# Moving the 160-edge tail block (products on PE, add on DVE) from before the main loop to after it

A Trainium2 kernel in raw Bass, reviewed for correctness before it was run.

## The reference

~~~python
import numpy as np
import jax
import jax.numpy as jnp
def _softmax(x, axis=-1):
    return jax.nn.softmax(x, axis=axis)
def _gelu(x):
    return jax.nn.gelu(x, approximate=True)
def _silu(x):
    return jax.nn.silu(x)
def _sigmoid(x):
    return jax.nn.sigmoid(x)
def _layernorm(x, axis=-1, eps=1e-05):
    m = jnp.mean(x, axis=axis, keepdims=True)
    v = jnp.var(x, axis=axis, keepdims=True)
    return (x - m) / jnp.sqrt(v + eps)
def _scatter_add(tgt, idx, src, axis=0):
    return tgt.at[idx].add(src)
def _segment_sum(src, seg, n):
    return jax.ops.segment_sum(src, seg, n)
kernel_name = 'mk_gnn_preln_d1_gnn_r8_f1d2cb'
def setup_inputs(seed: int=0):
    np.random.seed(seed)
    _w = jnp.asarray
    def _rec_inputs():
        import jax
        import jax.numpy as jnp
        _gk = jax.random.key(seed)
        x = -0.000202 + 1 * jax.random.normal(jax.random.fold_in(_gk, 1), (6250, 128), jnp.float32)
        src = jax.random.randint(jax.random.fold_in(_gk, 2), (100000,), 0, 6250, jnp.int32)
        dst = jax.random.randint(jax.random.fold_in(_gk, 3), (100000,), 0, 6250, jnp.int32)
        _o = jnp.argsort(dst, stable=True)
        src = src[_o]
        dst = dst[_o]
        edge_attr_128 = -8.16379e-05 + 0.999858 * jax.random.normal(jax.random.fold_in(_gk, 12), (100000, 128), jnp.float32)
        return (x, src, dst, edge_attr_128)
    x, src, dst, edge_attr_128 = _rec_inputs()
    def _L0_gnn_setup():
        import jax, jax.numpy as jnp
        import numpy as np
        N_NODES = 6250
        N_EDGES = 100000
        NODE_DIM = 128
        EDGE_DIM = 128
        OUT_FEATS = 128
        key = jax.random.key(seed)
        k1, k2, k3, k4, k5, k6 = jax.random.split(key, 6)
        node_features = jax.random.normal(k1, (N_NODES, NODE_DIM), dtype=jnp.float32)
        edge_features = jax.random.normal(k2, (N_EDGES, EDGE_DIM), dtype=jnp.float32)
        src = jax.random.randint(k3, (N_EDGES,), 0, N_NODES, dtype=jnp.int32)
        dst = jax.random.randint(k4, (N_EDGES,), 0, N_NODES, dtype=jnp.int32)
        in_dim = 2 * NODE_DIM + EDGE_DIM
        W = jax.random.normal(k5, (OUT_FEATS, in_dim), dtype=jnp.float32) / np.sqrt(in_dim)
        b = jax.random.normal(k6, (OUT_FEATS,), dtype=jnp.float32) * 0.01
        return {'node_features': node_features, 'edge_features': edge_features, 'src': src, 'dst': dst, 'W': W, 'b': b}
    _L0_gnn_all = _L0_gnn_setup()
    _L0_gnn_in = {k: v for k, v in _L0_gnn_all.items() if k in ('W', 'b')}
    del _L0_gnn_all
    return {'x': x, 'src': src, 'dst': dst, 'edge_attr_128': edge_attr_128, 'L0_gnn_W': _L0_gnn_in['W'], 'L0_gnn_b': _L0_gnn_in['b']}
def reference(x, src, dst, edge_attr_128, L0_gnn_W, L0_gnn_b):
    import jax
    import jax.numpy as jnp
    def _L0_gnn_ref(node_features, edge_features, src, dst, W, b):
        import jax, jax.numpy as jnp
        import numpy as np
        N_NODES = 6250
        N_EDGES = 100000
        NODE_DIM = 128
        EDGE_DIM = 128
        OUT_FEATS = 128
        agg_src = jax.ops.segment_sum(node_features[src], dst, num_segments=N_NODES)
        agg_edge = jax.ops.segment_sum(edge_features, dst, num_segments=N_NODES)
        h = jnp.concatenate([node_features, agg_src, agg_edge], axis=1)
        h = h @ W.T + b
        return jax.nn.relu(h)
    h = jnp.maximum(_layernorm(x, axis=-1), 0.0)
    x = x + _L0_gnn_ref(h, edge_attr_128, src, dst, L0_gnn_W, L0_gnn_b)
    return x
_drawn_inputs = setup_inputs
def setup_inputs(seed=0):
    import zlib
    import numpy as np
    out = dict(_drawn_inputs(seed))
    spreads = {}
    factors = {'L0_gnn_b': 25.993}
    for name, (base, spread) in spreads.items():
        noise = np.random.default_rng([zlib.crc32(name.encode()), seed]).standard_normal(out[name].shape)
        drawn = base * np.exp(spread * noise) if base else spread * noise
        out[name] = jnp.asarray(drawn.astype(out[name].dtype))
    for name, factor in factors.items():
        out[name] = (out[name] * factor).astype(out[name].dtype)
    return out
~~~

## The kernel before

This version passed the check below.

Parts that the change does not touch are left out, as marked.

~~~python
from contextlib import ExitStack
import concourse.bass as bass
import concourse.mybir as mybir
FP32, BF16, FP16, I32 = mybir.dt.float32, mybir.dt.bfloat16, mybir.dt.float16, mybir.dt.int32
ALU = mybir.AluOpType
ACT = mybir.ActivationFunctionType
AX = mybir.AxisListType
ds = bass.ds
P = 128
N, E, F = 6250, 100000, 128
EPS = 1e-5
NT = -(-N // P)
NLAST = N - (NT - 1) * P
CHUNKS = [(0, 8), (8, 16), (16, 24), (24, 32), (32, 40), (40, 46), (46, NT)]
NCH = len(CHUNKS)
CH = max(t1 - t0 for t0, t1 in CHUNKS)
HI_DVE = (3, 4, 6)
J = 5
SUB = P * J
ROW = 2 * SUB
TPR = ROW // P
ROWS = E // ROW
TAIL0 = ROWS * ROW
TJ = 2
TP = (E - TAIL0) // TJ
ROWP = ROWS + 2
STEPS = 2
RPS = 3
GRPS = RPS - 1
SPS = 2 * RPS
RPB, SPB = STEPS * RPS, STEPS * SPS
GPB = STEPS * GRPS
GSLOTS = 2 * GRPS
BODIES = ROWS // RPB
assert ROWS == BODIES * RPB
CPB = STEPS * TPR
APS = SPS + TPR
WIN = 64
CW = 13
WMID, CMID = (WIN - 1) / 2, (CW - 1) / 2
HI = 50
HALF = HI // 2 * CW
PARTS = 3
SLOTS = 3
HOTS = SPS
HOTS_AHEAD = 4
SPLITS = 3
CHOTS = TPR
EARLY = 4
TURN = 4
assert TURN * BODIES >= NT and RPB % SLOTS == 0 and SPB % HOTS == 0
GW = 448
GWINS = -(-N // GW)
GP, GJ = 125, 5
GSTEPS = E // (GP * GJ)
GPARTS = [(v, min(v + 5, GWINS)) for v in range(0, GWINS, 5)]
assert 5 * GSTEPS * GJ * 16 < 2 ** 16
assert GSTEPS * GP * GJ == E
ACCW = max(GW * GWINS, N + WIN)
FB = 4
def gnn_program(nc, x, src, dst, edge, W, b, out):
    nc.disable_value_cache = True
    ctx = ExitStack()
    with ctx:
        def sb(name, shape, dt):
            return ctx.enter_context(nc.sbuf_tensor(name, shape, dt))
        def sem(name):
            return ctx.enter_context(nc.semaphore(name))
        h_dram = nc.dram_tensor("h_table", [N, PARTS * F], BF16, kind="Internal").ap()
        h = sb("h", [P, TURN * BODIES, F], FP32)
        acc = sb("acc", [P, 2, ACCW], FP32)
        parts = sb("parts", [P, NT, PARTS, F], BF16)
        staged = sb("staged", [P, TURN, F], FP32)
        counts_flat = sb("counts", [P, HI * TPR * CW], BF16)
        counts = counts_flat[:, :].rearrange("p (q t w) -> p q t w", t=TPR, w=CW)
        edge_rows = sb("edge_rows", [P, SLOTS, 2, J * F], FP32)
        gathered = sb("gathered", [P, GSLOTS, J, PARTS * F], BF16)
        gather_idx = sb("gather_idx", [P, GPB, 2, J], I32)
        hot = sb("hot", [P, HOTS, J, WIN], FP32)
        hot_bf = sb("hot_bf", [P, GSLOTS, J, WIN], BF16)
        hot_code = sb("hot_code", [P, CHOTS, 2 * HALF], BF16)
        hot_lo = sb("hot_lo", [P, CHOTS, P], BF16)
# ... lines 83 to 87 left out
        iota_h = sb("iota_h", [P, 2 * HALF], FP16)
        iota_f = sb("iota_f", [P, WIN], FP32)
        w_in = sb("w_in", [P, 3 * F], FP32)
        wt = sb("wt", [P, 3, F], FP32)
# ... lines 92 to 103 left out
        flag = sb("flag", [1, 1], I32)
        tail_dst = sb("tail_dst", [TP, TJ], I32)
        tail_first = sb("tail_first", [TP, 1], I32)
        tail_first_f = sb("tail_first_f", [TP, 1], FP32)
        tail_rel = sb("tail_rel", [TP, TJ], FP32)
        tail_idx = sb("tail_idx", [TP, TJ], I32)
        tail_hot = sb("tail_hot", [TP, TJ, WIN], FP32)
        tail_hot_bf = sb("tail_hot_bf", [TP, TJ, WIN], BF16)
        tail_edges = stats[0:TP, :, :].rearrange("p t k -> p (t k)")[:, 0:TJ * F]
        tail_rows = w_in[0:TP, :].bitcast(BF16).rearrange("p (j f) -> p j f", j=TJ)
        lent = counts_flat[:, :].bitcast(FP32)
        rel_sub = lent[0:ROWS, 0:ROW]
# ... lines 116 to 122 left out
        count_ps = ctx.enter_context(nc.psum_tensor("count_ps", [P, 4, 512], FP32))
        win_ps = ctx.enter_context(nc.psum_tensor("win_ps", [P, 2, 512], FP32))
        apply_ps = ctx.enter_context(nc.psum_tensor("apply_ps", [P, 512], FP32))
        turn_ps = ctx.enter_context(nc.psum_tensor("turn_ps", [P, 512], FP32))
# ... lines 127 to 145 left out
        chot_ready, counted, counts_ready = sem("chot_ready"), sem("counted"), sem("counts_ready")
        applied, acc_step = sem("applied"), sem("acc_step")
        gathers_begun = sem("gathers_begun")
        tail_in, tail_gathered, tail_hot_ready = sem("tail_in"), sem("tail_gathered"), sem("tail_hot_ready")
        tail_done, sums_ready = sem("tail_done"), sem("sums_ready")
        g_in = [sem(f"g_in{k}") for k in range(len(GPARTS))]
        g_rows = [sem(f"g_rows{k}") for k in range(len(GPARTS))]
# ... lines 153 to 179 left out
        def _(sp):
            for c in range(NCH):
# ... lines 182 to 184 left out
                else:
                    sp.dma_start(h[:, t0:NT - 1, :], x_tiles(x, t0, NT - 1)).then_inc(x_in[c], 16)
                    sp.wait_ge(zero_tail, 1)
                    sp.dma_start(h[0:NLAST, NT - 1, :], x[(NT - 1) * P:N, :]).then_inc(x_in[c], 16)
            sp.dma_start(tail_dst[:, :], dst[TAIL0:E].rearrange("(p j) -> p j", j=TJ)).then_inc(small_in, 16)
            sp.dma_start(tail_idx[:, :], src[TAIL0:E].rearrange("(p j) -> p j", j=TJ)).then_inc(small_in, 16)
            sp.dma_start(tail_first[:, :], dst[TAIL0:TAIL0 + 1].rearrange("(a n) -> a n", a=1).to_broadcast([TP, 1])).then_inc(small_in, 16)
            sp.dma_start(tile_base[:, :], dst[0:TAIL0].rearrange("(a s n) -> a s n", a=1, n=P)[:, :, 0],
                          allow_slow_non_contiguous=True).then_inc(small_in, 16)
            def load_indices(row, r):
                k = gathered_rows(r)[1]
                ids = src[ds(row * ROW, ROW)].rearrange("(b p j) -> p b j", b=2, j=J)
                sp.dma_start(gather_idx[:, k, :, :], ids).then_inc(idx_in[k], 16)
            ahead = [r for r in range(SLOTS) if gathered_rows(r)[0]]
# ... lines 199 to 207 left out
            sp.wait_ge(ids_t, 6)
            general = sp.value_load(flag[0:1, 0:1], min_val=0, max_val=1)
            with sp.If(general):
                def load(step, n, g_in):
                    e0 = sp.snap(step * (GP * GJ))
                    sp.wait_ge(g_step, n + 1)
                    sp.dma_start(g_edges, edge[ds(e0, GP * GJ), :].rearrange("(p j) f -> p (j f)", j=GJ)).then_inc(g_in, 16)
                    sp.dma_start(g_idx, src[ds(e0, GP * GJ)].rearrange("(p j) -> p j", j=GJ)).then_inc(g_in, 16)
                    sp.dma_start(g_dst_i, dst[ds(e0, GP * GJ)].rearrange("(p j) -> p j", j=GJ)).then_inc(g_in, 16)
                for k, (v0, v1) in enumerate(GPARTS):
                    with sp.Fori(v0, v1) as v:
                        with sp.Fori(0, GSTEPS) as step:
                            load(step, v * GSTEPS + step, g_in[k])
            with sp.Else():
                sp.dma_start(tail_edges[:, :], edge[TAIL0:E, :].rearrange("(p j) f -> p (j f)", j=TJ)).then_inc(tail_in, 16)
                with sp.Fori(0, BODIES) as i:
                    for r in range(RPB):
                        row = sp.snap(i * RPB + r)
                        sp.wait_ge(subs_done, i * SPB + 2 * (r - SLOTS + 1) + SPB)
                        rows = edge[ds(row * ROW, ROW), :].rearrange("(b p j) f -> p b (j f)", b=2, j=J)
                        sp.dma_start(edge_rows[:, r % SLOTS, :, :], rows).then_inc(edges_in[r % SLOTS], 16)
                        if gathered_rows((r + SLOTS) % RPB)[0]:
# ... lines 230 to 247 left out
        def _(pool):
            pool.memset(ident[:, :], 0.0).then_inc(eye, 1)
            pool.wait_ge(eye, 1)
            pool.affine_select(out=ident[:, :], in_=ident[:, :], compare_op=ALU.not_equal, fill=1.0, base=0,
                               pattern=[[-1, P]], channel_multiplier=1).then_inc(eye, 1)
            pool.iota(iota_i, pattern=[[1, 2 * HALF]], base=0, channel_multiplier=0).then_inc(iota_done, 1)
            pool.wait_ge(iota_done, 1)
            pool.tensor_scalar(iota_h[:, :], iota_i, -CMID, None, ALU.add).then_inc(iota_done, 1)
            pool.tensor_scalar(iota_f[:, :], iota_i[:, 0:WIN], -WMID, None, ALU.add).then_inc(iota_done, 1)
            pool.memset(acc[:, 0, :], 0.0).then_inc(acc_zero, 1)
            subs, tiles = (dst_f.rearrange("r (s n) -> r s n", n=n) for n in (SUB, P))
            pool.wait_ge(ids_in, 32)
            pool.tensor_copy(dst_f, dst_i).then_inc(pool_step, 1)
            pool.wait_ge(pool_step, 1)
            pool.tensor_scalar(first_sub[:, :], subs[:, :, 0], WMID, None, ALU.add).then_inc(pool_step, 1)
            pool.tensor_scalar(first_tile[:, :], tiles[:, :, 0], CMID, None, ALU.add).then_inc(pool_step, 1)
            pool.wait_ge(pool_step, 3)
            pool.tensor_tensor(rel_sub.rearrange("r (s n) -> r s n", n=SUB), subs,
# ... lines 266 to 270 left out
            pool.wait_ge(src_ready, 1)
            pool.tensor_tensor(src_f, src_f, dst_f, ALU.add).then_inc(ids_ready, 1)
            for c in range(NCH):
                tiles = slice(*CHUNKS[c])
# ... lines 275 to 277 left out
                if c == 0:
                    pool.memset(acc[:, 1, :], 0.0).then_inc(acc_zero, 1)
            pool.wait_ge(flag_ready, 1)
            pool.wait_ge(h_stored, 16 * (NCH + 1))
            general = pool.value_load(flag[0:1, 0:1], min_val=0, max_val=1)
            with pool.If(general):
                pool.iota(g_iota_i, pattern=[[1, GW]], base=0, channel_multiplier=0).then_inc(g_iota, 1)
                pool.memset(g_zero, 0.0).then_inc(g_iota, 1)
                def gather(n, g_in, g_rows):
                    pool.wait_ge(g_in, 48 * (n + 1))
                    pool.sem_inc(gathers_begun, 1)
                    for j in range(GJ):
                        pool.indirect_dma_start(g_gathered[:, j, :], None, h_dram,
# ... lines 291 to 295 left out
            with pool.Else():
                pool.wait_ge(small_in, 16 * 4)
                for j in range(TJ):
                    pool.indirect_dma_start(tail_rows[:, j, :], None, h_dram,
                                            bass.IndirectOffsetOnAxis(ap=tail_idx[:, j:j + 1], axis=0)).then_inc(tail_gathered, 16)
                with pool.Fori(0, BODIES) as i:
                    for k in range(GPB):
                        pool.wait_ge(idx_in[k], (i + 1) * 16)
                        pool.sem_inc(gathers_begun, 1)
                        for b in range(2):
                            slot = (2 * k + b) % GSLOTS
                            n = k // GRPS * SPS + 2 * (k % GRPS + 1) + b
                            pool.wait_ge(subs_done, i * SPB + (n - SPS + 1 + SPB))
                            pool.sem_inc(gathers_begun, 1)
                            for j in range(J):
                                pool.indirect_dma_start(
# ... lines 312 to 315 left out
        def _(act):
# ... lines 317 to 344 left out
            act.wait_ge(wt_ps, 1)
            act.copy(wt[:, :, :], win_ps[:, 0, 0:3 * F].rearrange("p (k f) -> p k f", k=3)).then_inc(wt_ready, 1)
            for n, arr in enumerate((rel_t, rel_t, code_t, code_t, lo_t, lo_t)):
                act.wait_ge(ids_t, n + 1)
# ... lines 349 to 351 left out
            act.wait_ge(flag_ready, 1)
            general = act.value_load(flag[0:1, 0:1], min_val=0, max_val=1)
            def stage(i):
                act.wait_ge(own_done, i + 1)
                act.copy(staged[:, :, :], h[:, ds(i * TURN, TURN), :]).then_inc(staged_ready, 1)
            def copy_turned(i):
                act.wait_ge(turned, i + 1)
# ... lines 359 to 382 left out
        def _(dve):
# ... lines 384 to 411 left out
                link(dve.tensor_scalar(lo_i, src_i, P - 1, None, ALU.bitwise_and))
            def floats():
                dve.tensor_scalar(lo_f, lo_i, -CMID, None, ALU.add)
                link(dve.tensor_scalar(src_f, src_i, CW / P, CMID * CW / P, ALU.mult, ALU.subtract))
            def high():
                dve.scalar_tensor_tensor(out=src_f, in0=lo_f, scalar=-CW / P, in1=src_f, op0=ALU.mult, op1=ALU.add
                                         ).then_inc(src_ready, 1)
            def far_sub():
                dve.wait_ge(dst_rel, 2)
                dve.tensor_reduce(worst[0:ROWS, 0:1], rel_sub, AX.X, ALU.max, apply_absolute_value=True)
            def far_tile():
                link(dve.tensor_reduce(worst[0:ROWS, 1:2], dst_f, AX.X, ALU.max, apply_absolute_value=True))
                link(dve.scalar_tensor_tensor(out=outside[0:ROWS, 0:1], in0=worst[0:ROWS, 0:1], scalar=WMID - CMID,
                                              in1=worst[0:ROWS, 1:2], op0=ALU.subtract, op1=ALU.max))
                dve.sem_inc(outside_ready, 1)
            def far_tail():
                dve.wait_ge(small_in, 16 * 4)
                dve.tensor_copy(tail_rel[:, :], tail_dst[:, :])
                link(dve.tensor_copy(tail_first_f[:, :], tail_first[:, :]))
                link(dve.tensor_scalar(tail_rel[:, :], tail_rel[:, :], tail_first_f[:, 0:1], WMID, ALU.subtract, ALU.subtract))
                link(dve.tensor_reduce(worst[0:TP, 0:1], tail_rel[:, :], AX.X, ALU.max, apply_absolute_value=True))
                dve.tensor_scalar(outside[0:TP, 1:2], worst[0:TP, 0:1], WMID - CMID, None, ALU.subtract).then_inc(outside_ready, 1)
            def residue(c):
                tiles = slice(*CHUNKS[c])
                if c in HI_DVE:
                    dve.wait_ge(h_ready, c + 1)
                    link(dve.tensor_copy(parts[:, tiles, 0, :], h[:, tiles, :]))
                else:
                    dve.wait_ge(hi_ready, sum(k not in HI_DVE for k in range(c + 1)))
                if c >= SPLITS:
                    dve.wait_ge(parts_ready, c - SPLITS + 1)
                dve.tensor_tensor(split(c), h[:, tiles, :], parts[:, tiles, 0, :], ALU.subtract).then_inc(res_ready, 1)
            between = {0: low, 1: floats, 2: high, 5: far_tail, 6: far_sub}
            moments(0)
            for c in range(NCH):
                if c + 1 < NCH:
                    moments(c + 1)
                scales(c)
                if c in between:
                    between[c]()
                if c > 0:
                    residue(c - 1)
            far_tile()
            residue(NCH - 1)
            dve.wait_ge(flag_ps, 1)
            link(dve.tensor_reduce(flag_f[:, :], turn_ps[0:1, 0:2 * P], AX.X, ALU.max))
            link(dve.tensor_scalar(flag_f[:, :], flag_f[:, :], CMID + 0.25, None, ALU.is_gt))
            dve.tensor_copy(flag[:, :], flag_f[:, :]).then_inc(flag_ready, 1)
            dve.wait_ge(flag_ready, 1)
            dve.wait_ge(acc_zero, 2)
            dve.wait_ge(iota_done, 3)
            dve.wait_ge(ids_copied, 6)
            general = dve.value_load(flag[0:1, 0:1], min_val=0, max_val=1)
            def own_term(i):
                dve.wait_ge(own_done, i + 2)
                dve.tensor_tensor(h[:, ds(i * TURN, TURN), :], turn_ps[:, :].rearrange("p (t f) -> p t f", f=F),
                                  b_all[:, :].unsqueeze(1).to_broadcast([P, TURN, F]), ALU.add).then_inc(own_ready, 1)
            with dve.If(general):
                with dve.Fori(0, BODIES) as i:
                    own_term(i)
                dve.wait_ge(g_iota, 2)
                dve.tensor_copy(g_iota_f, g_iota_i).then_inc(g_dve, 1)
                dve.wait_ge(g_dve, 1)
                for k, (v0, v1) in enumerate(GPARTS):
                    with dve.Fori(v0, v1) as v:
                        with dve.Fori(0, GSTEPS) as step:
                            n = v * GSTEPS + step
                            dve.wait_ge(g_in[k], (n - v0 * GSTEPS + 1) * 48)
                            dve.wait_ge(g_step, n + 1)
                            dve.tensor_copy(g_dst, g_dst_i).then_inc(g_dve, 1)
                            dve.wait_ge(g_dve, n + v + 2)
                            for j in range(GJ):
                                dve.tensor_scalar(g_hots[:, j, :], g_iota_f[0:GP, :], g_dst[:, j:j + 1], None, ALU.is_equal)
                                last = dve.tensor_scalar(g_hots_bf[:, j, :], g_iota_f[0:GP, :], g_dst[:, j:j + 1], None, ALU.is_equal)
                            last.then_inc(g_hot, 1)
                        dve.wait_ge(g_closed, v + 1)
                        dve.tensor_copy(acc[:, :, ds(v * GW, GW)], win_ps[:, :, 0:GW]).then_inc(g_saved, 1)
                        dve.tensor_scalar(g_iota_f, g_iota_f, float(GW), None, ALU.add).then_inc(g_dve, 1)
                        dve.wait_ge(g_dve, (v + 1) * (GSTEPS + 1) + 1)
                dve.wait_ge(g_saved, GWINS + 1)
                dve.sem_inc(sums_ready, 1)
            with dve.Else():
                def sub_hot(n, s):
                    dve.wait_ge(subs_done, n + (SPB - HOTS + 1))
                    rel = rel_t[:, ds(n * J, J)].unsqueeze(2).to_broadcast([P, J, WIN])
                    places = iota_f[:, :].unsqueeze(1).to_broadcast([P, J, WIN])
                    last = dve.tensor_tensor(hot[:, s % SPS, :, :], rel, places, ALU.is_equal)
                    if s % SPS >= 2:
                        last = dve.tensor_tensor(hot_bf[:, s % SPS - 2, :, :], rel, places, ALU.is_equal)
                    last.then_inc(hot_ready, 1)
                def count_hot(i, q, c):
                    t = i * (RPB * TPR) + (q * RPS * TPR + c)
                    dve.wait_ge(counted, i * CPB + (q * TPR + c + 1))
                    dve.tensor_scalar(hot_lo[:, c, :], iota_h[:, 0:P], lo_t[:, ds(t, 1)], None, ALU.is_equal)
                    dve.tensor_scalar(hot_code[:, c, :], iota_h[:, :], code_t[:, ds(t, 1)], None, ALU.is_equal
                                      ).then_inc(chot_ready, 1)
                def bases(ap):
                    return nc.values_load_multi_w_load_instructions(
                        ap, engines=[dve.engine], min_val=0, max_val=N - 1,
                        skip_runtime_bounds_check_because="each is an edge's dst, which names a node")[1]
                def add_sub(i, q, s, n, base):
                    dve.wait_ge(subs_done, i * SPB + (q * SPS + s + SPB + 1))
                    dve.wait_ge(acc_step, i * (STEPS * APS) + ((q + 1) * APS + n))
                    k = 2 if s >= 2 else 1
                    o = acc[:, 0:k, ds(base, WIN)]
                    dve.tensor_tensor(o, o, win_ps[:, s % 2, 0:k * WIN].rearrange("p (k w) -> p k w", k=k), ALU.add
                                      ).then_inc(acc_step, 1)
                def add_tile(i, q, c, n, base):
                    if c == 0:
                        dve.wait_ge(applied, i * STEPS + q + 2)
                    o = acc[:, 1, ds(base, CW)]
                    dve.wait_ge(acc_step, i * (STEPS * APS) + ((q + 1) * APS + n))
                    dve.tensor_tensor(o, o, apply_ps[:, c * CW:(c + 1) * CW], ALU.add).then_inc(acc_step, 1)
                for v in (tail_hot, tail_hot_bf):
                    dve.tensor_tensor(v[:, :, :], tail_rel[:, :].unsqueeze(2).to_broadcast([TP, TJ, WIN]),
                                      iota_f[0:TP, :].unsqueeze(1).to_broadcast([TP, TJ, WIN]), ALU.is_equal).then_inc(tail_hot_ready, 1)
                for s in range(HOTS_AHEAD):
                    sub_hot(s, s)
                for c in range(TPR):
                    count_hot(0, 0, c)
                base = dve.value_load(tail_first[0:1, 0:1], min_val=0, max_val=N - 1)
                dve.wait_ge(tail_done, 1)
                o = acc[:, :, ds(base, WIN)]
                dve.tensor_tensor(o, o, win_ps[:, 0, 0:2 * WIN].rearrange("p (k w) -> p k w", k=2), ALU.add
                                  ).then_inc(acc_step, APS)
                with dve.Fori(0, BODIES) as i:
                    for q in range(STEPS):
                        s0 = q * SPS
                        first = bases(tile_base[0:1, ds((i * SPB + s0) * J, SPS * J)].rearrange("a (s j) -> a s j", j=J)[:, :, 0])
                        for s in range(HOTS_AHEAD, SPS):
                            sub_hot(i * SPB + (s0 + s), s0 + s)
                        for s in range(4):
                            add_sub(i, q, s, s, first[s])
                        for c in range(TPR):
                            count_hot(i, q + 1, c)
                        for s in range(SPS, SPS + HOTS_AHEAD):
                            sub_hot(i * SPB + (s0 + s), s0 + s)
                        tiles = bases(tile_base[0:1, ds((i * RPB + q * RPS) * TPR, TPR)])
                        half = TPR // 2
                        for k in range(2):
                            for c in range(k * half, (k + 1) * half):
                                add_tile(i, q, c, 4 + k + c, tiles[c])
                            add_sub(i, q, 4 + k, 4 + (k + 1) * half + k, first[4 + k])
                    own_term(i)
                dve.wait_ge(acc_step, (BODIES * STEPS + 1) * APS)
                dve.sem_inc(sums_ready, 1)
            dve.wait_ge(own_ready, BODIES + 1)
            for g, (t0, t1) in enumerate(groups):
                w = (t1 - t0) * F
                rows = in_use(t1 - 1)
                if g == 0:
                    dve.wait_ge(x_back[0], 16)
                if t1 > NT // 2:
                    dve.wait_ge(x_back[1], 32)
                dve.wait_ge(last_done, g + 1)
                hg = h[0:rows, t0:t1, :]
                dve.tensor_tensor(hg, hg, count_ps[0:rows, g % 4, 0:w].rearrange("p (t f) -> p t f", f=F), ALU.add
                                  ).then_inc(last_sum, 1)
                dve.wait_ge(last_sum, g + 1)
                dve.scalar_tensor_tensor(out=hg, in0=hg, scalar=0.0, in1=x_again[0:rows, t0:t1, :],
                                         op0=ALU.max, op1=ALU.add).then_inc(out_ready, 1)
        @block.tensor
        def _(pe):
            pe.wait_ge(eye, 2)
            pe.wait_ge(w_ld, 32)
            for k in range(3):
                last = pe.transpose(win_ps[:, 0, k * F:(k + 1) * F], w_in[:, k * F:(k + 1) * F], ident[:, :])
            last.then_inc(wt_ps, 1)
            def ids_out(n, c):
                return count_ps[:, n % 4, c * ROWS:(c + 1) * ROWS]
            eye_r = ident[0:ROWS, 0:ROWS]
            pe.wait_ge(dst_rel, 1)
            for q in range(2):
                view = rel_sub[:, q * SUB:(q + 1) * SUB].rearrange("r (p j) -> r j p", j=J)
                for j in range(J):
                    last = pe.transpose(ids_out(q, j), view[:, j, :], eye_r)
                last.then_inc(ids_t, 1)
            pe.wait_ge(ids_ready, 1)
            for n, arr in ((2, src_f), (3, src_f), (4, lo_f), (5, lo_f)):
                if n == 4:
                    pe.wait_ge(outside_ready, 2)
                    for k in range(2):
                        last = pe.transpose(turn_ps[0:1, k * P:(k + 1) * P], outside[:, k:k + 1], ident[:, :])
                    last.then_inc(flag_ps, 1)
                if n >= 4:
                    pe.wait_ge(ids_copied, n - 3)
                for c in range(J):
                    at = (n % 2) * J + c
                    last = pe.transpose(ids_out(n, c), arr[:, at * P:(at + 1) * P], eye_r)
                last.then_inc(ids_t, 1)
            pe.wait_ge(wt_ready, 1)
            pe.wait_ge(ids_copied, 6)
            def turn(i):
                pe.wait_ge(staged_ready, i + 1)
                pe.wait_ge(own_ready, i + 1)
                for k in range(TURN):
                    last = pe.transpose(turn_ps[:, k * P:(k + 1) * P], staged[:, k, :], ident[:, :])
                last.then_inc(turned, 1)
            def own_product(i):
                pe.wait_ge(turn_copied, i + 1)
                for k in range(TURN):
                    last = pe.matmul(turn_ps[:, k * P:(k + 1) * P], staged[:, k, :], wt[:, 0, :], start=True, stop=True)
                last.then_inc(own_done, 1)
            pe.wait_ge(flag_ready, 1)
            general = pe.value_load(flag[0:1, 0:1], min_val=0, max_val=1)
            pe.sem_inc(own_done, 1)
            pe.sem_inc(own_ready, 1)
            with pe.If(general):
                pe.wait_ge(parts_ready, NCH)
                with pe.Fori(0, BODIES) as i:
                    turn(i)
                    own_product(i)
                pe.wait_ge(g_iota, 2)
                pe.sem_inc(g_step, 1)
                def products(m, n, g_in, g_rows):
                    pe.wait_ge(g_in, 48 * (m + 1))
                    pe.wait_ge(g_rows, 16 * GJ * (m + 1))
                    pe.wait_ge(g_hot, n + 1)
                    for j in range(GJ):
                        pe.matmul(win_ps[:, 0, 0:GW], g_edges[:, j * F:(j + 1) * F], g_hots[:, j, :], start=False, stop=False)
                        for m in range(PARTS):
                            last = pe.matmul(win_ps[:, 1, 0:GW], g_gathered[:, j, m * F:(m + 1) * F], g_hots_bf[:, j, :],
                                             start=False, stop=False)
                    last.then_inc(g_step, 1)
                pe.sem_inc(g_saved, 1)
                for part, (v0, v1) in enumerate(GPARTS):
                    with pe.Fori(v0, v1) as v:
                        pe.wait_ge(g_saved, v + 1)
                        for k in range(2):
                            pe.matmul(win_ps[:, k, 0:GW], g_zero[:, 0:P], g_zero[:, :], start=True, stop=False)
                        with pe.Fori(0, GSTEPS) as step:
                            n = v * GSTEPS + step
                            products(n - v0 * GSTEPS, n, g_in[part], g_rows[part])
                        for k in range(2):
                            last = pe.matmul(win_ps[:, k, 0:GW], g_zero[:, 0:P], g_zero[:, :], start=False, stop=True)
                        last.then_inc(g_closed, 1)
            with pe.Else():
                pe.sem_inc(subs_done, SPB)
                pe.sem_inc(counted, CHOTS)
                pe.sem_inc(applied, 1)
                pe.sem_inc(counts_ready, 2)
                def sub_block(i, q, s):
                    r, n = q * RPS + s // 2, q * SPS + s
                    if s % 2 == 0:
                        pe.wait_ge(edges_in[r % SLOTS], i * (RPB // SLOTS * 16) + (r // SLOTS + 1) * 16)
                    pe.wait_ge(hot_ready, i * SPB + (n + 1))
                    pe.wait_ge(acc_step, i * (STEPS * APS) + (adds_through(n - 2) + APS))
                    for j in range(J):
                        last = pe.matmul(win_ps[:, n % 2, 0:WIN], edge_rows[:, r % SLOTS, s % 2, j * F:(j + 1) * F],
                                         hot[:, n % HOTS, j, :], start=j == 0, stop=j == J - 1)
                    if s >= 2:
                        k = s - 2
                        pe.wait_ge(rows_in[k], i * (STEPS * 16 * J) + (q + 1) * 16 * J)
                        for m in range(J * PARTS):
                            j, part = m // PARTS, m % PARTS
                            last = pe.matmul(win_ps[:, n % 2, WIN:2 * WIN], gathered[:, k, j, part * F:(part + 1) * F],
                                             hot_bf[:, k, j, :], start=m == 0, stop=m == J * PARTS - 1)
                    last.then_inc(subs_done, 1)
                def count(i, q, c):
                    pe.wait_ge(chot_ready, i * CPB + (q * TPR + c + 1))
                    pe.wait_ge(counts_ready, i * CPB + (q * TPR + c + 1))
                    for k in range(2):
                        last = pe.matmul(count_ps[:, 2 * (c % 2) + k, 0:HALF], hot_lo[:, c, :],
                                         hot_code[:, c, k * HALF:(k + 1) * HALF], start=True, stop=True)
                    last.then_inc(counted, 1)
                def apply(i, q):
                    pe.wait_ge(counts_ready, i * CPB + (q + 1) * TPR + 2)
                    pe.wait_ge(parts_ready, NCH)
                    pe.wait_ge(acc_step, i * (STEPS * APS) + (adds_through(q * SPS - 1) + APS))
                    for m in range(NT * PARTS):
                        last = pe.matmul(apply_ps[:, 0:TPR * CW], parts[:, m // PARTS, m % PARTS, :],
                                         counts[:, m // PARTS, :, :].rearrange("p t w -> p (t w)"),
                                         start=m == 0, stop=m == NT * PARTS - 1)
                    last.then_inc(applied, 1)
                for c in range(EARLY):
                    count(0, 0, c)
                pe.wait_ge(tail_hot_ready, 2)
                pe.wait_ge(tail_in, 16)
                pe.wait_ge(tail_gathered, 16 * TJ)
                for j in range(TJ):
                    pe.matmul(win_ps[:, 0, 0:WIN], tail_edges[:, j * F:(j + 1) * F], tail_hot[:, j, :], start=j == 0, stop=j == TJ - 1)
                for m in range(TJ * PARTS):
                    j, part = m // PARTS, m % PARTS
                    last = pe.matmul(win_ps[:, 0, WIN:2 * WIN], tail_rows[:, j, part * F:(part + 1) * F], tail_hot_bf[:, j, :],
                                     start=m == 0, stop=m == TJ * PARTS - 1)
                last.then_inc(tail_done, 1)
                with pe.Fori(0, BODIES) as i:
                    for q in range(STEPS):
                        for s, (c0, c1) in enumerate(((4, 6), (6, 8), (8, 9), (9, 10))):
                            for c in range(c0, c1):
                                count(i, q, c)
                            sub_block(i, q, s)
                        apply(i, q)
                        if q == 0:
                            turn(i)
                        else:
                            own_product(i)
                        for s in (4, 5):
                            for c in (2 * s - 8, 2 * s - 7):
                                count(i, q + 1, c)
                            sub_block(i, q, s)
                pe.wait_ge(counts_ready, BODIES * CPB + EARLY + 2)
            pe.wait_ge(sums_ready, 1)
            for g, (t0, t1) in enumerate(groups):
                if g >= 4:
                    pe.wait_ge(last_sum, g - 3)
                for t in range(t0, t1):
                    rows = in_use(t)
                    o = count_ps[0:rows, g % 4, (t - t0) * F:(t - t0 + 1) * F]
                    pe.matmul(o, acc[:, 0, t * P:t * P + rows], wt[:, 2, :], start=True, stop=False)
                    last = pe.matmul(o, acc[:, 1, t * P:t * P + rows], wt[:, 1, :], start=False, stop=True)
                last.then_inc(last_done, 1)
def adds_through(n):
    q, s = n // SPS, n % SPS
    return q * APS + (s + 1 if s < 4 else s + 1 + (s - 3) * (TPR // 2))
_INS = ["x", "src", "dst", "edge_attr_128", "L0_gnn_W", "L0_gnn_b"]
def kernel(**inputs):
    import numpy as np
    from concourse import bacc
    from concourse.bass_utils import run_bass_kernel_spmd
    nc = bacc.Bacc("TRN2", target_bir_lowering=False, num_devices=1)
    arrays, args = {}, []
    for name in _INS:
        a = np.ascontiguousarray(inputs[name])
        arrays[name] = a
        args.append(nc.dram_tensor(name, a.shape, mybir.dt.from_np(a.dtype), kind="ExternalInput").ap())
    out = nc.dram_tensor("out", (N, F), FP32, kind="ExternalOutput").ap()
    gnn_program(nc, *args, out)
    return run_bass_kernel_spmd(nc, [arrays], core_ids=[0]).results[0]["out"]
~~~

## The change

The last 160 edges do not fill a row of the main loop and are summed separately into one 64-node window of `acc`. This version takes that block off the start-up path. DVE opens the accumulator chain with `dve.sem_inc(acc_step, APS)`, so the loop no longer waits for the tail's gather and products. PE forms the tail products once the loop has ended, and DVE adds them last, with that add signalling `sums_ready`.

~~~diff
--- before.py
+++ after.py
@@ -528,13 +528,9 @@
                 for s in range(HOTS_AHEAD):
                     sub_hot(s, s)
                 for c in range(TPR):
                     count_hot(0, 0, c)
-                base = dve.value_load(tail_first[0:1, 0:1], min_val=0, max_val=N - 1)
-                dve.wait_ge(tail_done, 1)
-                o = acc[:, :, ds(base, WIN)]
-                dve.tensor_tensor(o, o, win_ps[:, 0, 0:2 * WIN].rearrange("p (k w) -> p k w", k=2), ALU.add
-                                  ).then_inc(acc_step, APS)
+                dve.sem_inc(acc_step, APS)
                 with dve.Fori(0, BODIES) as i:
                     for q in range(STEPS):
                         s0 = q * SPS
                         first = bases(tile_base[0:1, ds((i * SPB + s0) * J, SPS * J)].rearrange("a (s j) -> a s j", j=J)[:, :, 0])
@@ -552,10 +548,14 @@
                             for c in range(k * half, (k + 1) * half):
                                 add_tile(i, q, c, 4 + k + c, tiles[c])
                             add_sub(i, q, 4 + k, 4 + (k + 1) * half + k, first[4 + k])
                     own_term(i)
+                base = dve.value_load(tail_first[0:1, 0:1], min_val=0, max_val=N - 1)
+                dve.wait_ge(tail_done, 1)
                 dve.wait_ge(acc_step, (BODIES * STEPS + 1) * APS)
-                dve.sem_inc(sums_ready, 1)
+                o = acc[:, :, ds(base, WIN)]
+                dve.tensor_tensor(o, o, win_ps[:, 0, 0:2 * WIN].rearrange("p (k w) -> p k w", k=2), ALU.add
+                                  ).then_inc(sums_ready, 1)
             dve.wait_ge(own_ready, BODIES + 1)
             for g, (t0, t1) in enumerate(groups):
                 w = (t1 - t0) * F
                 rows = in_use(t1 - 1)
@@ -684,18 +684,8 @@
                                          start=m == 0, stop=m == NT * PARTS - 1)
                     last.then_inc(applied, 1)
                 for c in range(EARLY):
                     count(0, 0, c)
-                pe.wait_ge(tail_hot_ready, 2)
-                pe.wait_ge(tail_in, 16)
-                pe.wait_ge(tail_gathered, 16 * TJ)
-                for j in range(TJ):
-                    pe.matmul(win_ps[:, 0, 0:WIN], tail_edges[:, j * F:(j + 1) * F], tail_hot[:, j, :], start=j == 0, stop=j == TJ - 1)
-                for m in range(TJ * PARTS):
-                    j, part = m // PARTS, m % PARTS
-                    last = pe.matmul(win_ps[:, 0, WIN:2 * WIN], tail_rows[:, j, part * F:(part + 1) * F], tail_hot_bf[:, j, :],
-                                     start=m == 0, stop=m == TJ * PARTS - 1)
-                last.then_inc(tail_done, 1)
                 with pe.Fori(0, BODIES) as i:
                     for q in range(STEPS):
                         for s, (c0, c1) in enumerate(((4, 6), (6, 8), (8, 9), (9, 10))):
                             for c in range(c0, c1):
@@ -710,8 +700,18 @@
                             for c in (2 * s - 8, 2 * s - 7):
                                 count(i, q + 1, c)
                             sub_block(i, q, s)
                 pe.wait_ge(counts_ready, BODIES * CPB + EARLY + 2)
+                pe.wait_ge(tail_hot_ready, 2)
+                pe.wait_ge(tail_in, 16)
+                pe.wait_ge(tail_gathered, 16 * TJ)
+                for j in range(TJ):
+                    pe.matmul(win_ps[:, 0, 0:WIN], tail_edges[:, j * F:(j + 1) * F], tail_hot[:, j, :], start=j == 0, stop=j == TJ - 1)
+                for m in range(TJ * PARTS):
+                    j, part = m // PARTS, m % PARTS
+                    last = pe.matmul(win_ps[:, 0, WIN:2 * WIN], tail_rows[:, j, part * F:(part + 1) * F], tail_hot_bf[:, j, :],
+                                     start=m == 0, stop=m == TJ * PARTS - 1)
+                last.then_inc(tail_done, 1)
             pe.wait_ge(sums_ready, 1)
             for g, (t0, t1) in enumerate(groups):
                 if g >= 4:
                     pe.wait_ge(last_sum, g - 3)
~~~

## The check

The check is the build for the chip, then a run in the instruction-level simulator with its race detector on. The run must end, and the outputs must be finite and agree with the reference within bounds. The ways it can end:

A. it passes
B. a data race: two accesses to the same memory (SBUF, PSUM or DRAM) that nothing orders, a PSUM bank conflict among them
C. a semaphore race: a wait that different increments can meet, or an increment or clear that is not ordered with a wait and can change what the wait sees
D. deadlock or hang: instructions wait on each other for ever, whether the build finds the cycle, the simulator stops, or the run times out
E. NaN or inf turns up in an output or on the way
F. wrong values: finite, but they differ from the reference by more than the check allows
G. a read of memory that was never written or still holds another tile's data, or an access out of bounds
H. the build refuses the kernel: no space, an operand or instruction that the hardware rules do not allow, or a check of the builder such as low-precision accumulation
I. the chip stops the program with an error

## The review, before the run

**Constants.** SPS = 6, TPR = 10, APS = 16, STEPS = 2, SPB = 12, ROWS = 78, BODIES = 13, TP = 80.

**PSUM `win_ps`, bank 0 (riskiest).** Sub-block n writes `win_ps[:, n % 2, ...]`, and DVE's `add_sub` reads it. PE reuses a bank only after `pe.wait_ge(acc_step, ... + (adds_through(n - 2) + APS))`. In the old position, the tail's use of bank 0 was closed by its own `.then_inc(acc_step, APS)`. Sub-block 0 needs `adds_through(-2) + APS` = -6 + 16 = 10, which only the tail add could supply.

In the new position, the last earlier user of bank 0 is sub-block n = 10 (q = 1, s = 4) of body i = 12.
- Its reader is `add_sub(i, q, 4, ...)`, which DVE runs after five `add_tile` calls.
- That add raises `acc_step` to 12·32 + adds_through(10) + 16 = 384 + 26 + 16 = 426.
- PE's last wait on `acc_step` is in sub-block n = 11: 384 + adds_through(9) + 16 = 384 + 20 + 16 = 420. That covers the adds through s = 3 only.

PE then waits on `counts_ready`, `tail_hot_ready`, `tail_in` and `tail_gathered`, and issues `pe.matmul(win_ps[:, 0, 0:WIN], tail_edges...)`.
- `tail_hot_ready` was raised by DVE before the loop. `tail_in` and `tail_gathered` come from early DMAs.
- `counts_ready` is raised as the count products are evacuated. The last of these (c = 2, 3) are issued before sub-block 11 and depend on `counted` and `applied`. In the code shown, none of them depends on DVE's adds after `apply`.
- `turn` and `own_product` wait on `own_ready` and `turn_copied`, neither of which reaches the same body's q = 1, s = 4 add.

So nothing orders the tail's write of bank 0 after DVE's read for n = 10. A fourteenth body's sub-block 0 would have waited for exactly 426. The tail has no such wait.

DVE's own `dve.wait_ge(acc_step, (BODIES * STEPS + 1) * APS)` protects only DVE's later tail add, not PE's write. In practice PE has sub-block 11 to work through first, so the values may well come out right. The order still rests on timing alone. The Trainium skill's page "PSUM — Partial Sum Buffer" says a TensorE write and a VectorE read on one bank and quadrant must be guarded by a semaphore, since the hardware does not arbitrate.

**Bank 1.** `add_sub` for s = 5 reads bank 1 and the tail writes bank 0, so these are safe.

**First use of `win_ps` in the loop.** The weight transposes there are read by ACT before `wt_ready`, which PE awaits. Removing the leading tail is safe.

**`acc_step` totals.** 16 from `sem_inc` plus 13·32 gives 432 = 27·16, matching the final wait. Only DVE increments it.

**`acc`.** The tail add follows the wait for 432 and `tail_done`, and its completion raises `sums_ready`. PE waits for that before the final products. The zeroing is covered by `acc_zero` 2. Safe.

**Tail operands.** `tail_edges` (in `stats`) and `tail_rows` (in `w_in`) now live through the loop. No shown loop code writes either. `tail_hot`, `tail_hot_bf` and `tail_first` have their own storage. The omitted aliases, `x_again` among them, are a small residual doubt.

**Deadlock.** PE's tail needs only early signals plus the final `counts_ready`, and DVE needs `tail_done`, which PE reaches without DVE's last add. There is no cycle.

**Shapes and numerics.** The matmuls and their start/stop flags are unchanged. The order of fp32 addition moves slightly, which is harmless.

**Least trust.** The first tail matmul after the loop, into `win_ps[:, 0, ...]`. It needs a PE wait on `acc_step` for at least 426.

A 5%, B 89%, C 2%, D 1%, E 0.5%, F 1.5%, G 0.5%, H 0.3%, I 0.2%.

Forecast: B

## The result

The version failed with a data race.

~~~text
PsumBankConflict: PSUM bank conflict (core 0): PE WRITE(win_ps) and the earlier DVE READ(win_ps) both use PSUM bank 4, partitions 0-31, and nothing orders them: the earlier instruction is DVE instruction #1373 and engine PE is only synchronized with DVE instructions through #1349. Two engines may not access one 2048-byte PSUM bank within the same 32-partition quadrant at the same time, reads included and whether or not their bytes overlap (here partitions 0-127 on DVE and 0-127 on PE): the bank is one single-ported RAM per partition and the hardware does not arbitrate. On trn2 the NEFF runs to completion and NRT reports TRAINIUM_NC_ERROR_TYPE_PSUM_COLLISION (NRT_EXEC_COMPLETED_WITH_ERR, code 1004), a colliding read can return corrupted data and a colliding Activation or DVE write is mostly dropped; measured for every pairing of a PE write, an Activation read or write and a DVE read or write in one block, clean across quadrants and across banks. Order the two with a semaphore wait, or put them on different banks. (neuron-cc's scheduler fences such pairs, in a pass concourse does not run; Tile serializes the accesses to each PSUM bank.)
Prior Instruction I-2898 : DVE TensorTensor out=[dt.float32@acc_set:R[DVE_tmp_2905][[12628, 128], [6314, 2], [1, 64]]] in=[dt.float32@acc_set:R[DVE_tmp_2901][[12628, 128], [6314, 2], [1, 64]], dt.float32@win_ps_set:[[1024, 128], [1, 128]]] op=AluOpType.add  update:S[acc_step]++1
Current Instruction I-4373 :  PE Matmult wait:S[tail_gathered]>=32 out=[dt.float32@win_ps_set:[[1024, 128], [1, 64]]] in=[dt.float32@tail_hot_set:[[128, 80], [1, 64]], dt.float32@stats_set:[[294, 80], [1, 128]]] start_tensor_calc=True stop_tensor_calc=False tile_size=(128, 128) tile_position=(0, 0) 
~~~

## The repair

A later version passed the same check. Against the failing version:

~~~diff
--- before.py
+++ after.py
@@ -695,18 +695,19 @@
                         if q == 0:
                             turn(i)
                         else:
                             own_product(i)
                         for s in (4, 5):
                             for c in (2 * s - 8, 2 * s - 7):
                                 count(i, q + 1, c)
                             sub_block(i, q, s)
                 pe.wait_ge(counts_ready, BODIES * CPB + EARLY + 2)
+                pe.wait_ge(acc_step, (BODIES - 1) * STEPS * APS + adds_through(SPB - 2) + APS)
                 pe.wait_ge(tail_hot_ready, 2)
                 pe.wait_ge(tail_in, 16)
                 pe.wait_ge(tail_gathered, 16 * TJ)
                 for j in range(TJ):
                     pe.matmul(win_ps[:, 0, 0:WIN], tail_edges[:, j * F:(j + 1) * F], tail_hot[:, j, :], start=j == 0, stop=j == TJ - 1)
                 for m in range(TJ * PARTS):
                     j, part = m // PARTS, m % PARTS
                     last = pe.matmul(win_ps[:, 0, WIN:2 * WIN], tail_rows[:, j, part * F:(part + 1) * F], tail_hot_bf[:, j, :],
                                      start=m == 0, stop=m == TJ * PARTS - 1)
~~~

## Why

**Lines at fault.** The diff moves PE's tail products below the loop but gives them no wait on the last reader of their bank. The first PSUM write there is `pe.matmul(win_ps[:, 0, 0:WIN], tail_edges...)`. Between the loop and that write stand only waits on `counts_ready`, `tail_hot_ready`, `tail_in` and `tail_gathered`.

**What protected the bank before.** In the loop, `sub_block` waits on `acc_step` up to `adds_through(n - 2) + APS`, the add that last read the same half of `win_ps`. The tail at the head of the loop needed no such wait, because no sub-block had used `win_ps` yet. Its own add supplied the opening 16, so sub-block 0 waited for it (it needs -6 + 16 = 10).

**The arithmetic.**
- Sub-block n = 10 of the last body (i = 12) is the last user of bank 0 before the tail. Its reader is `add_sub(i, q, 4, ...)`, which raises `acc_step` to 384 + 26 + 16 = 426.
- PE's last `acc_step` wait is in sub-block n = 11 and asks for 384 + 20 + 16 = 420. That covers the adds through s = 3.
- Between 420 and 426 lie five `add_tile` adds and then the s = 4 add.

**The message.** It names a DVE read of `win_ps` in bank 4 and a PE matmul with `tail_hot_set` and `stats_set` operands, waiting on `tail_gathered`. The DVE add has the two-plane `acc` output used for s >= 2, and 128 `win_ps` columns as input. Among the adds that read bank 0, s = 4 is the one left open.

The numbers #1349 and #1373 agree with this if only compute instructions are counted, which the message does not confirm. After the s = 3 add, DVE issues 20 instructions for ten `count_hot` calls, 6 for four `sub_hot` calls, 5 `add_tile` adds and then the s = 4 add. That makes the s = 4 add the 32nd. In the code shown, PE's newest DVE signal is `chot_ready` from the fourth `count_hot` (c = 3), the 8th. The gap is 32 - 8 = 24 = 1373 - 1349.

**The repair.** It adds one line, `pe.wait_ge(acc_step, (BODIES - 1) * STEPS * APS + adds_through(SPB - 2) + APS)`. This is 384 + 26 + 16 = 426, the value the s = 4 add produces. Only DVE raises `acc_step` in the code shown, and each add first waits for the count left by the one before it, so 426 cannot be reached early. The wait makes the read finish before the bank is written, so it cures the fault and does not merely silence the check. Bank 1 needs no wait, since the tail never writes it.

It cannot deadlock. In PE's code, sub-blocks 10 and 11 and the last `apply` stand before the new wait. DVE's adds up to s = 4 need only these and earlier signals. DVE's `dve.wait_ge(tail_done, 1)` stands after all those adds.

The opening `sem_inc(acc_step, APS)` and the late add that raises `sums_ready` stay as they were. The repaired version keeps both and passes.

**Not settled.** Neither run shows whether the two accesses would overlap in time, or whether the failing version's values would have been right.

## On a chip

It could do harm if the two accesses overlap: the Trainium skill's "PSUM — Partial Sum Buffer" says a TensorE write and a VectorE read on one bank and quadrant raise `PSUM_COLLISION` (status 1004) and the read can return wrong data. By the code, a tail matmul with `start=True` that lands before the add would also replace the sums of sub-block 10. Whether timing lets either happen is not shown.

## The review in hindsight

The review was right. The deciding step set the 426 that the s = 4 add produces against PE's last `acc_step` wait of 420, and then checked that none of the tail's own waits closed the difference. It also named the missing wait, with the value that the repair uses.

There is one real gap. The review compared 426 with PE's newest wait on `acc_step` alone and never listed `chot_ready`, which `count(i, q + 1, c)` waits on just before sub-block 11. That signal comes from DVE after the s = 3 add, so it carries PE's knowledge further than 420 does. It still stops short: DVE's program places those `count_hot` calls before the `add_tile` calls and the s = 4 add. Counting along that order would have closed the point, and it fits the #1349 in the message.

The remark that the values "may well come out right" is not supported by any run shown.

## What to carry to other kernels

When a block moves from before a loop to after it, list every buffer it writes and find the last reader of each in the final trip; protection that came from standing first does not move with the block. In a rotation over two banks, code after the loop that writes a bank needs the wait on that bank's last reader that the next trip's user would have made, or another order that covers it. A wait on the adding engine before its own later add does not hold back another engine's write. Compute the semaphore value that the last reader produces and compare it with the newest value the writer has waited for, through every semaphore that links the two engines.
